# A change to a kernel

A Trainium2 kernel in raw Bass for eight cores. Each change is traced through the code before it is run; then its result is given, and at the end why.

## The inputs

From the reference program:

~~~python
kernel_name = 'mk_sandwich_d1_jaxref_2048_734a41'
def setup_inputs(seed: int = 0):
    np.random.seed(seed)
    _w = jnp.asarray
    def _L0_attn_setup():
        import jax, jax.numpy as jnp
        import numpy as np
        B, S, D, H = (2, 2048, 2048, 16)
        HD = D // H
        key = jax.random.key(seed)
        ks = jax.random.split(key, 5)
        scale = 0.02
        return {'hidden_states': jax.random.normal(ks[0], (B, S, D), dtype=jnp.float32), 'Wqkv_w': jax.random.normal(ks[1], (3 * D, D), dtype=jnp.float32) * scale, 'Wqkv_b': jax.random.normal(ks[2], (3 * D,), dtype=jnp.float32) * scale, 'out_w': jax.random.normal(ks[3], (D, D), dtype=jnp.float32) * scale, 'out_b': jax.random.normal(ks[4], (D,), dtype=jnp.float32) * scale}
    _L0_attn_in = _L0_attn_setup()
    def _L0_ffn_setup():
        import jax, jax.numpy as jnp
        import numpy as np
        LHS_BITS = 8
        RHS_BITS = 8
        def fake_quant(x, bits, axes):
            qmax = 2.0 ** (bits - 1) - 1.0
            amax = jnp.max(jnp.abs(x), axis=axes, keepdims=True)
            scale = jnp.where(amax > 0, amax / qmax, jnp.ones_like(amax))
            q = jnp.clip(jnp.round(x / scale), -qmax, qmax) * scale
            return x + jax.lax.stop_gradient(q - x)
        key = jax.random.key(seed)
        k1, k2, k3 = jax.random.split(key, 3)
        B, S, D, F = (4, 2048, 2048, 2048)
        x = jax.random.normal(k1, (B, S, D), dtype=jnp.float32)
        kernel = jax.random.normal(k2, (D, F), dtype=jnp.float32) * (1.0 / np.sqrt(D))
        bias = jax.random.normal(k3, (F,), dtype=jnp.float32) * 0.02
        return {'x': x, 'kernel': kernel, 'bias': bias}
    _L0_ffn_in = _L0_ffn_setup()
    _d = {
        "L0_attn_hidden_states": _L0_attn_in["hidden_states"],
        "L0_attn_Wqkv_w": _L0_attn_in["Wqkv_w"],
        "L0_attn_Wqkv_b": _L0_attn_in["Wqkv_b"],
        "L0_attn_out_w": _L0_attn_in["out_w"],
        "L0_attn_out_b": _L0_attn_in["out_b"],
        "L0_ffn_kernel": _L0_ffn_in["kernel"],
        "L0_ffn_bias": _L0_ffn_in["bias"],
    }
    _x0 = _d["L0_attn_hidden_states"]
    _d["L0_attn_hidden_states"] = jax.random.normal(jax.random.fold_in(jax.random.key(seed), 1), (4, 4096, 2048), dtype=_x0.dtype)
    del _x0
    return _d
~~~

## The kernel

This version passes the check below. Parts that the changes do not touch are left out, as marked.

~~~python
import numpy as np
from contextlib import ExitStack
import concourse.bass as bass
import concourse.mybir as mybir
from concourse.bass_utils import run_bass_kernel_spmd
F32 = mybir.dt.float32
BF16 = mybir.dt.bfloat16
I32 = mybir.dt.int32
AF = mybir.ActivationFunctionType
OP = mybir.AluOpType
AX = mybir.AxisListType.X
B, S, D, H, HD = 4, 4096, 2048, 16, 128
TA, TO = 4096, 2048
DC = 16
SMS = 0.08838834764831845
NCORE = 8
def v_group(t, vg):
    if vg >= 2:
        return 256 + 32 * (vg - 2) + t
    if t >= 16:
        return 224 + 16 * vg + t - 16
    return 4 * vg + t if t < 4 else 2 * t + vg
def v_count(n):
    return n if n < 32 else n - 192
Q0, K0 = 32, 96
G_CHUNKS = [3, 3, 3, 3, 2, 3, 3, 3, 3, 3, 3]
G_FIRST = [sum(G_CHUNKS[:g]) for g in range(11)]
NG = 11
DEN_G = 4
NT = 64
HEADROOM = 60.0
ROUND = 12582912.0
def build_program():
    nc = bass.Bass("TRN2", target_bir_lowering=False)
    x_in = nc.dram_tensor("x", [TA, D], F32, kind="ExternalInput").ap()
    wqk = nc.dram_tensor("wqk", [128, 32 * 2048], F32, kind="ExternalInput").ap()
    wv_d = nc.dram_tensor("wv", [128, 4 * 8192], F32, kind="ExternalInput").ap()
    wo_d = nc.dram_tensor("wo", [128, 16 * 2048], F32, kind="ExternalInput").ap()
    kern_d = nc.dram_tensor("kern", [128, 16 * 2048], F32, kind="ExternalInput").ap()
    kernT_d = nc.dram_tensor("kernT", [128, 16 * 2048], F32, kind="ExternalInput").ap()
    bqkv_d = nc.dram_tensor("bqkv", [128, 48], F32, kind="ExternalInput").ap()
    bvrow_d = nc.dram_tensor("bvrow", [1, 2048], F32, kind="ExternalInput").ap()
    obrow_d = nc.dram_tensor("obrow", [1, 2048], F32, kind="ExternalInput").ap()
    fbrow_d = nc.dram_tensor("fbrow", [1, 2048], F32, kind="ExternalInput").ap()
    out_d = nc.dram_tensor("out", [TO, D], F32, kind="ExternalOutput").ap()
    khh = nc.dram_tensor("khh", [H, 128, TA], BF16, kind="Internal").ap()
    vhh = nc.dram_tensor("vhh", [32, 128, 2048], BF16, kind="Internal").ap()
    qhh = nc.dram_tensor("qhh", [H, 128, TO], BF16, kind="Internal").ap()
    ctxh = nc.dram_tensor("ctxh", [H, 128, TO], BF16, kind="Internal").ap()
    sksh = nc.dram_tensor("sksh", [2048], F32, kind="Internal").ap()
    skrh = nc.dram_tensor("skrh", [2048], F32, kind="Internal").ap()
    nqh = nc.dram_tensor("nqh", [H, TO], BF16, kind="Internal").ap()
    mkh = nc.dram_tensor("mkh", [4, 32], F32, kind="Internal").ap()
    nch = nc.dram_tensor("nch", [H, TO], BF16, kind="Internal").ap()
    bqh = nc.dram_tensor("bqh", [1, 2048], BF16, kind="Internal").ap()
    ctx = ExitStack()
    E = ctx.enter_context
    def sem(name):
        return E(nc.semaphore(name))
    def pair(name):
        return [sem(name + "0"), sem(name + "1")]
    stage_end = sem("stage_end")
    bias_ld, fb_ld = sem("bias_ld"), sem("fb_ld")
    kt_ld, kt_max = pair("kt_ld"), sem("kt_max")
    skale_ok, skale_st = sem("skale_ok"), sem("skale_st")
    const_ok, fbias_ok, fbias_st = sem("const_ok"), sem("fbias_ok"), sem("fbias_st")
    x_ld = pair("x_ld")
    ln1_v, ln1_s, ident_ok = sem("ln1_v"), sem("ln1_s"), sem("ident_ok")
    h1t_mm, h1t_ev = sem("h1t_mm"), sem("h1t_ev")
    w_ld = pair("w_ld")
    wv0_ld = [sem("wv0_ld%d" % i) for i in range(4)]
    wv_ld = [None, sem("wv1_ld"), sem("wv2_ld"), sem("wv3_ld")]
    bv_ld = sem("bv_ld")
    proj_mm, proj_ev = sem("proj_mm"), sem("proj_ev")
    qk_st = [sem("qk_st%d" % i) for i in range(4)]
    v_st = pair("v_st")
    sq_ok, nrm_mm, nrm_ev = sem("sq_ok"), sem("nrm_mm"), sem("nrm_ev")
    nq_st, kmax_ok, mk_st, bnd_ld = pair("nq_st"), sem("kmax_ok"), sem("mk_st"), sem("bnd_ld")
    bnd_v, bnd_s, shift_ok, shift_st = sem("bnd_v"), sem("bnd_s"), sem("shift_ok"), sem("shift_st")
    sk_ld = sem("sk_ld")
    k_ld, v_ld, q_ld = pair("k_ld"), pair("v_ld"), pair("q_ld")
    kern_ld, kern_q = sem("kern_ld"), sem("kern_q")
    s_mm, p_exp, pv_mm, ctx_ev = sem("s_mm"), sem("p_exp"), sem("pv_mm"), sem("ctx_ev")
    acc_ok, den_ok, den_mm, den_ev = sem("acc_ok"), sem("den_ok"), sem("den_mm"), sem("den_ev")
    ctx_st = [sem("ctx_st%d" % i) for i in range(4)]
    wo_ld = [sem("wo_ld%d" % i) for i in range(4)]
    ob_ld, bq_ld, ct_ld = sem("ob_ld"), sem("bq_ld"), pair("ct_ld")
    xr_ld = [sem("xr_ld%d" % i) for i in range(4)]
    out_mm, ffn_mm, xqt_mm, xqt_ev = sem("out_mm"), sem("ffn_mm"), sem("xqt_mm"), sem("xqt_ev")
    var_ok, rstd_ok, nm_ok, t_ok = sem("var_ok"), sem("rstd_ok"), sem("nm_ok"), sem("t_ok")
    m3_ok, c_ok, inv_ok, cs_ok, q_ok = sem("m3_ok"), sem("c_ok"), sem("inv_ok"), sem("cs_ok"), sem("q_ok")
    z_ev, zs_ok, zr_ok, ab_ok, u_ok = sem("z_ev"), sem("zs_ok"), sem("zr_ok"), sem("ab_ok"), sem("u_ok")
    out_ok, out_st = sem("out_ok"), pair("out_st")
    ones_f = E(nc.sbuf_tensor("ones_f", [1, 128], F32))
    ones_rbf = E(nc.sbuf_tensor("ones_rbf", [1, 128], BF16))
    epsv = E(nc.sbuf_tensor("epsv", [128, 1], F32))
    bqkv = E(nc.sbuf_tensor("bqkv_sb", [128, 48], F32))
    smal = E(nc.sbuf_tensor("smal", [128, 16], F32))
    sm1 = E(nc.sbuf_tensor("sm1", [1, 16], F32))
    skT = E(nc.sbuf_tensor("skT", [128, 16], F32))
    skpT = E(nc.sbuf_tensor("skpT", [128, 16], F32))
    skrT = E(nc.sbuf_tensor("skrT", [128, 16], F32))
    onesm = E(nc.sbuf_tensor("onesm", [128, 128], BF16))
    ident = E(nc.sbuf_tensor("ident", [128, 128], BF16))
    st1 = ExitStack()
    A1 = st1.enter_context
    h1fm = A1(nc.sbuf_tensor("h1fm", [128, 16 * 4096], BF16))
    wvb = [A1(nc.sbuf_tensor("wvb0", [128, 8192], BF16)), A1(nc.sbuf_tensor("wvb1", [128, 8192], BF16))]
    wfc = [A1(nc.sbuf_tensor("wfc0", [128, 2048], BF16)), A1(nc.sbuf_tensor("wfc1", [128, 2048], BF16))]
    bvB = A1(nc.sbuf_tensor("bvB", [128, 2048], BF16))
    qk = [A1(nc.sbuf_tensor("qk%d" % i, [128, 512], BF16)) for i in range(4)]
    sq = [A1(nc.sbuf_tensor("sq%d" % i, [128, 512], BF16)) for i in range(4)]
    vst = [A1(nc.sbuf_tensor("vst0", [128, 512], BF16)), A1(nc.sbuf_tensor("vst1", [128, 512], BF16))]
    nqrow = [A1(nc.sbuf_tensor("nqrow0", [128, 512], BF16)), A1(nc.sbuf_tensor("nqrow1", [128, 512], BF16))]
    nk2 = A1(nc.sbuf_tensor("nk2", [128, 32], F32))
    bn1 = A1(nc.sbuf_tensor("bn1", [128, 24], F32))
    mv1 = [A1(nc.sbuf_tensor("mv10", [128, 2], F32)), A1(nc.sbuf_tensor("mv11", [128, 2], F32))]
    nm1 = [A1(nc.sbuf_tensor("nm10", [128, 1], F32)), A1(nc.sbuf_tensor("nm11", [128, 1], F32))]
    rs1 = [A1(nc.sbuf_tensor("rs10", [128, 2], F32)), A1(nc.sbuf_tensor("rs11", [128, 2], F32))]
    st1x = ExitStack()
    xst = [st1x.enter_context(nc.sbuf_tensor("xst0", [128, 2048], F32)),
           st1x.enter_context(nc.sbuf_tensor("xst1", [128, 2048], F32))]
    h1t = st1x.enter_context(nc.sbuf_tensor("h1t", [128, 2048], BF16))
    st1x.close()
    ktst = [A1(nc.sbuf_tensor("ktst0", [128, 2048], F32)), A1(nc.sbuf_tensor("ktst1", [128, 2048], F32))]
    fb_row, bq_row = ktst[0][0:1, :], ktst[1][0:1, 0:1024].bitcast(BF16)
    kmax = A1(nc.sbuf_tensor("kmax", [128, 9], F32))
    bndq = A1(nc.sbuf_tensor("bndq", [128, 256], BF16))
    bnd = A1(nc.sbuf_tensor("bnd", [128, 256], F32))
    shift = A1(nc.sbuf_tensor("shift", [128, 256], BF16))
    st1.close()
    ps3 = ExitStack()
    psS = [ps3.enter_context(nc.psum_tensor("psS0", [128, 1536], F32)),
           ps3.enter_context(nc.psum_tensor("psS1", [128, 1536], F32))]
    psO = [ps3.enter_context(nc.psum_tensor("psO0", [128, 512], F32)),
           ps3.enter_context(nc.psum_tensor("psO1", [128, 512], F32))]
    ps3.close()
    ps1 = ExitStack()
    psT = ps1.enter_context(nc.psum_tensor("psT", [128, 2048], BF16))
    psN = [ps1.enter_context(nc.psum_tensor("psN0", [128, 512], F32)),
           ps1.enter_context(nc.psum_tensor("psN1", [128, 512], F32))]
    ps1.close()
    psY = E(nc.psum_tensor("psY", [128, 2048], F32))
    ps4 = ExitStack()
    psQ = ps4.enter_context(nc.psum_tensor("psQ", [128, 2048], BF16))
    ps4.close()
    psF = E(nc.psum_tensor("psF", [128, 2048], F32))
    psB = [psF[:, k * 512:(k + 1) * 512] for k in range(4)]
    st3a = ExitStack()
    kq = st3a.enter_context(nc.sbuf_tensor("kq", [128, 16 * 2048], BF16))
    wob3 = st3a.enter_context(nc.sbuf_tensor("wob3", [128, 8192], BF16))
    ctxt0 = st3a.enter_context(nc.sbuf_tensor("ctxt0", [128, 2048], BF16))
    st3 = ExitStack()
    A3 = st3.enter_context
    Kh = [A3(nc.sbuf_tensor("Kh0", [128, 4096], BF16))]
    Vh = [A3(nc.sbuf_tensor("Vh0", [128, 4096], BF16))]
    Qh = [A3(nc.sbuf_tensor("Qh0", [128, 2048], BF16))]
    negc = [A3(nc.sbuf_tensor("negc0", [128, 2048], BF16))]
    SKb = A3(nc.sbuf_tensor("SKb", [128, 2048], F32))
    RSKb = A3(nc.sbuf_tensor("RSKb", [128, 2048], F32))
    kst = A3(nc.sbuf_tensor("kst0", [128, 2048], F32))
    Kh.append(A3(nc.sbuf_tensor("Kh1", [128, 4096], BF16)))
    Vh.append(A3(nc.sbuf_tensor("Vh1", [128, 4096], BF16)))
    Qh.append(A3(nc.sbuf_tensor("Qh1", [128, 2048], BF16)))
    negc.append(A3(nc.sbuf_tensor("negc1", [128, 2048], BF16)))
    P = [A3(nc.sbuf_tensor("P%d" % i, [128, 3072 if i < 5 else 1536], BF16)) for i in range(6)]
    acc = A3(nc.sbuf_tensor("acc", [128, 3072], BF16))
    acc2 = A3(nc.sbuf_tensor("acc2", [128, 1536], BF16))
    acc3 = A3(nc.sbuf_tensor("acc3", [128, 512], BF16))
    accb = A3(nc.sbuf_tensor("accb", [128, 512], BF16))
    ctxst = [A3(nc.sbuf_tensor("ctxst0", [128, 512], BF16)), A3(nc.sbuf_tensor("ctxst1", [128, 512], BF16))]
    rden = A3(nc.sbuf_tensor("rden", [128, 512], F32))
    st3.close()
    st4 = ExitStack()
    A4 = st4.enter_context
    wob = [A4(nc.sbuf_tensor("wob%d" % i, [128, 8192], BF16)) for i in range(3)] + [wob3]
    ctxt = [ctxt0, A4(nc.sbuf_tensor("ctxt1", [128, 2048], BF16))]
    xt = [A4(nc.sbuf_tensor("xt%d" % i, [128, 2048], BF16)) for i in range(4)]
    xc = A4(nc.sbuf_tensor("xc", [128, 2048], F32))
    xq = A4(nc.sbuf_tensor("xq", [128, 2048], BF16))
    xqT = A4(nc.sbuf_tensor("xqT", [128, 2048], BF16))
    zt = [A4(nc.sbuf_tensor("zt0", [128, 2048], F32)), A4(nc.sbuf_tensor("zt1", [128, 2048], F32))]
    zq = A4(nc.sbuf_tensor("zq", [128, 2048], BF16))
    bqB = A4(nc.sbuf_tensor("bqB", [128, 2048], BF16))
    obr = A4(nc.sbuf_tensor("obr", [128, 512], BF16))
    bnO = A4(nc.sbuf_tensor("bnO", [128, 24], F32))
    bnX = A4(nc.sbuf_tensor("bnX", [128, 24], F32))
    bnZ = A4(nc.sbuf_tensor("bnZ", [128, 24], F32))
    mvO = A4(nc.sbuf_tensor("mvO", [128, 2], F32))
    mvX = A4(nc.sbuf_tensor("mvX", [128, 2], F32))
    mvZ = A4(nc.sbuf_tensor("mvZ", [128, 2], F32))
    var2 = A4(nc.sbuf_tensor("var2", [128, 2], F32))
    rstd2 = A4(nc.sbuf_tensor("rstd2", [128, 2], F32))
    nm = A4(nc.sbuf_tensor("nm", [128, 1], F32))
    m3 = A4(nc.sbuf_tensor("m3", [128, 1], F32))
    r3 = A4(nc.sbuf_tensor("r3", [128, 2], F32))
    amax = A4(nc.sbuf_tensor("amax", [128, 2], F32))
    sx = [A4(nc.sbuf_tensor("sx0", [128, 1], F32)), A4(nc.sbuf_tensor("sx1", [128, 1], F32))]
    zmax = A4(nc.sbuf_tensor("zmax", [128, 8], F32))
    za = A4(nc.sbuf_tensor("za", [128, 1], F32))
    zb = A4(nc.sbuf_tensor("zb", [128, 1], F32))
    st4.close()
    st3a.close()
    def sync_program(e):
        def load_ctx(i):
            e.dma_start(ctxt[i % 2][:].rearrange("p (h t) -> p h t", h=H),
                        ctxh[:, :, i * 128:(i + 1) * 128].transpose([1, 0, 2])).then_inc(ct_ld[i % 2], 16)
        def store_out(j):
            e.wait_ge(out_ok, j + 1)
            e.dma_start(out_d[j * 128:(j + 1) * 128, :], zt[j % 2][:]).then_inc(out_st[j % 2], 16)
        def load_x(i):
            if i >= 2:
                e.wait_ge(ln1_s, i - 1)
            e.dma_start(xst[i % 2][:], x_in[i * 128:(i + 1) * 128, :]).then_inc(x_ld[i % 2], 16)
        def store_v(t, vg):
            m = v_count(v_group(t, vg))
            e.wait_ge(proj_ev, v_group(t, vg) + 1)
            e.dma_start(vhh[t][:, vg * 512:(vg + 1) * 512], vst[m % 2][:]).then_inc(v_st[m % 2], 16)
        def store_norms(head):
            e.wait_ge(nrm_ev, head + 1)
            e.dma_start(nqh[head:head + 1, :].rearrange("o (r f) -> (o r) f", r=4),
                        nqrow[head % 2][0:128:32, :]).then_inc(nq_st[head % 2], 16)
# ... lines 223 to 267 left out
        e.dma_start(sksh.rearrange("(c p) -> p c", p=128), skpT[:],
                    allow_slow_non_contiguous=True).then_inc(skale_st, 16)
        e.dma_start(skrh.rearrange("(c p) -> p c", p=128), skrT[:],
                    allow_slow_non_contiguous=True).then_inc(skale_st, 16)
        e.wait_ge(kmax_ok, 1)
        e.dma_start(mkh[:], nk2[0:128:32, :]).then_inc(mk_st, 16)
# ... lines 274 to 277 left out
        for head in range(H):
            e.dma_start(kmax[head * 8:(head + 1) * 8, 0:8].rearrange("p (r c) -> p r c", r=4),
                        mkh[:, 2 * head:2 * head + 2].partition_broadcast(8),
                        allow_slow_non_contiguous=True).then_inc(bnd_ld, 16)
        for t in range(16, 32):
            store_v(t, 0)
        e.wait_ge(fbias_ok, 1)
        e.dma_start(bqh[:], bq_row).then_inc(fbias_st, 16)
        e.wait_ge(shift_ok, 1)
        e.dma_start(nch.rearrange("h (b f) -> (h b) f", b=8), shift[:]).then_inc(shift_st, 16)
        for t in range(16, 32):
            store_v(t, 1)
# ... lines 290 to 301 left out
        def load_head(h):
            p = h % 2
            if h >= 2:
                e.wait_ge(pv_mm, 4 * NG * (h - 1))
            e.dma_start(Kh[p][:], khh[h][:, :]).then_inc(k_ld[p], 16)
            e.dma_start(Vh[p][:], vhh[:, :, h * 128:(h + 1) * 128].transpose([1, 0, 2])).then_inc(v_ld[p], 16)
            e.dma_start(Qh[p][:], qhh[h][:, :]).then_inc(q_ld[p], 16)
            e.dma_start(negc[p][0:96:32, :], nch[h:h + 1, :].broadcast_to([3, TO])).then_inc(q_ld[p], 16)
        load_head(0)
        e.dma_start(SKb[:], sksh.rearrange("(o f) -> o f", o=1).broadcast_to([128, 2048])).then_inc(sk_ld, 16)
        e.dma_start(RSKb[:], skrh.rearrange("(o f) -> o f", o=1).broadcast_to([128, 2048])).then_inc(sk_ld, 16)
        for t in range(NT):
            h, qt = t // 4, t % 4
            if t % 3 == 0 and t < 48:
                if t >= 3:
                    e.wait_ge(kern_q, t // 3)
                e.dma_start(kst[:], kern_d[:, t // 3 * 2048:(t // 3 + 1) * 2048]).then_inc(kern_ld, 16)
            if qt == 0 and h + 1 < H:
                load_head(h + 1)
            e.wait_ge(ctx_ev, t + 1)
            e.dma_start(ctxh[h, :, qt * 512:(qt + 1) * 512], ctxst[t % 2][:]).then_inc(ctx_st[qt], 16)
            if t == 60:
                e.wait_ge(ctx_st[0], 256)
                load_ctx(0)
        e.wait_ge(stage_end, 8)
        e.dma_start(bqB[:], bqh.broadcast_to([128, 2048])).then_inc(bq_ld, 16)
        for i in range(1, 16):
            if i % 4 == 0:
                e.wait_ge(ctx_st[i // 4], 256)
            if i >= 2:
                e.wait_ge(out_mm, 4 * (i - 1))
            load_ctx(i)
            if i >= 4:
                store_out(i - 4)
# ... lines 336 to 339 left out
    def gpsimd_program(e):
# ... lines 341 to 344 left out
        for k in range(4):
            e.dma_start(wvb[0][:, k * 2048:(k + 1) * 2048], wv_d[:, k * 2048:(k + 1) * 2048]).then_inc(wv0_ld[k], 16)
        e.dma_start(bvB[:], bvrow_d[:].broadcast_to([128, 2048])).then_inc(bv_ld, 16)
        e.wait_ge(x_ld[1], 32)
        e.dma_start(wvb[1][:], wv_d[:, 8192:16384]).then_inc(wv_ld[1], 16)
        e.wait_ge(x_ld[0], 16 * 7)
        for fc in range(32):
            if fc >= 2:
                e.wait_ge(proj_mm, Q0 + 4 * (fc - 1) if fc <= 17 else K0 + 8 * (fc - 17))
            e.dma_start(wfc[fc % 2][:], wqk[:, fc * 2048:(fc + 1) * 2048]).then_inc(w_ld[fc % 2], 16)
        e.wait_ge(proj_mm, v_group(31, 0) + 1)
# ... lines 356 to 361 left out
        def load_wo(fg):
            e.dma_start(wob[fg][:].rearrange("p (dc f) -> p dc f", dc=16),
                        wo_v[:, :, fg * 512:(fg + 1) * 512]).then_inc(wo_ld[fg], 16)
        load_wo(3)
        e.wait_ge(pv_mm, 4 * NG * 15)
        e.wait_ge(kern_q, 16)
        load_wo(0)
# ... lines 369 to 376 left out
    def tensor_program(e):
        def turn(i):
            e.wait_ge(ln1_s, i + 1)
            if i >= 1:
                e.wait_ge(h1t_ev, i)
            for dc in range(DC):
                tr = e.transpose(psT[:, dc * 128:(dc + 1) * 128], h1t[:, dc * 128:(dc + 1) * 128], ident[:])
            tr.then_inc(h1t_mm, 1)
        def project_v(t, vg):
            n = v_group(t, vg)
            e.wait_ge(h1t_ev, t + 1)
            if n >= 4:
                e.wait_ge(proj_ev, n - 3)
            for dc in range(DC):
                if n == 0 and dc % 4 == 0:
                    e.wait_ge(wv0_ld[dc // 4], 16)
                mm = e.matmul(psB[n % 4], h1fm[:, dc * 4096 + t * 128:dc * 4096 + (t + 1) * 128],
                              wvb[vg % 2][:, dc * 512:(dc + 1) * 512], start=(dc == 0), stop=(dc == DC - 1))
            mm.then_inc(proj_mm, 1)
        def project_qk(n, fc, tt):
            e.wait_ge(proj_ev, n - 3)
            for dc in range(DC):
                mm = e.matmul(psB[n % 4], wfc[fc % 2][:, dc * 128:(dc + 1) * 128],
                              h1fm[:, dc * 4096 + tt * 512:dc * 4096 + (tt + 1) * 512],
                              start=(dc == 0), stop=(dc == DC - 1))
            mm.then_inc(proj_mm, 1)
        def norms(u):
            e.wait_ge(sq_ok, u + 1)
            if u >= 2:
                e.wait_ge(nrm_ev, u - 1)
            for k in range(4):
                mm = e.matmul(psN[u % 2][32 * k:32 * k + 32, :], onesm[:, 0:32], sq[k][:],
                              start=True, stop=True, tile_position=(0, 32 * k), skip_group_check=True)
            mm.then_inc(nrm_mm, 1)
        e.wait_ge(ident_ok, 1)
        turn(0)
# ... lines 413 to 433 left out
        for fc in range(16):
            e.wait_ge(w_ld[fc % 2], 16 * (8 + fc // 2 + 1))
            if fc == 0:
                e.wait_ge(h1t_ev, 32)
            for half in range(2):
                for tt in range(4 * half, 4 * half + 4):
                    project_qk(K0 + 8 * fc + tt, fc, tt)
                norms(15 + 2 * fc + half)
        for t in range(16, 32):
            project_v(t, 0)
# ... lines 444 to 453 left out
        def values(n):
            t, g = n // NG, n % NG
            h = t // 4
            if g == 0:
                if t >= 2:
                    e.wait_ge(ctx_ev, t - 1)
                if t % 4 == 0:
                    e.wait_ge(v_ld[h % 2], 16 * (h // 2 + 1))
            for j in range(G_CHUNKS[g]):
                kc = G_FIRST[g] + j
                col = j * 512 + (G_CHUNKS[g - 1] * 512 if g % 2 else 0)
                mm = e.matmul(psO[t % 2][:], Vh[h % 2][:, kc * 128:(kc + 1) * 128], P[g // 2][:, col:col + 512],
                              start=(kc == 0), stop=(kc == 31), skip_group_check=True)
            mm.then_inc(pv_mm, 1)
        n = 0
        for t in range(NT):
            h, qt = t // 4, t % 4
            p = h % 2
            if qt == 0:
                e.wait_ge(k_ld[p], 16 * (h // 2 + 1))
                e.wait_ge(q_ld[p], 32 * (h // 2 + 1))
            for g in range(NG):
                if n >= 2:
                    e.wait_ge(p_exp, n - 1)
                if t >= 1 and g == DEN_G:
                    e.wait_ge(den_ok, t)
                    e.matmul(psS[n % 2][:, 1024:1536], onesm[:], accb[:], start=True, stop=True).then_inc(den_mm, 1)
                if t >= 1 and g == DEN_G + 2:
                    e.wait_ge(den_ev, t)
                for j in range(G_CHUNKS[g]):
                    r = 32 * j
                    e.matmul(psS[n % 2][:, j * 512:(j + 1) * 512], onesm[r:r + 1, :],
                             negc[p][r:r + 1, qt * 512:(qt + 1) * 512], start=True, stop=False)
                for j in range(G_CHUNKS[g]):
                    kc = G_FIRST[g] + j
                    mm = e.matmul(psS[n % 2][:, j * 512:(j + 1) * 512], Kh[p][:, kc * 128:(kc + 1) * 128],
                                  Qh[p][:, qt * 512:(qt + 1) * 512], start=False, stop=True)
                mm.then_inc(s_mm, 1)
                if n >= 2:
                    values(n - 2)
                n += 1
        e.wait_ge(p_exp, n)
        values(n - 2)
        values(n - 1)
        e.wait_ge(den_ok, NT)
        e.matmul(psS[0][:, 1024:1536], onesm[:], accb[:], start=True, stop=True).then_inc(den_mm, 1)
        e.drain().then_inc(stage_end, 1)
        e.wait_ge(stage_end, 8)
        e.wait_ge(ob_ld, 16)
        for i in range(18):
            if i < 16:
# ... lines 505 to 507 left out
                for fg in range(4):
                    r = 32 * fg
                    e.matmul(psY[:, fg * 512:(fg + 1) * 512], onesm[r:r + 1, :], obr[r:r + 1, :],
                             start=True, stop=False, tile_position=(r, 0))
                for fg in range(4):
                    e.wait_ge(wo_ld[fg], 16)
                    for dc in range(DC):
                        mm = e.matmul(psY[:, fg * 512:(fg + 1) * 512], ctxt[i % 2][:, dc * 128:(dc + 1) * 128],
                                      wob[fg][:, dc * 512:(dc + 1) * 512], start=False, stop=(dc == DC - 1))
                    mm.then_inc(out_mm, 1)
            if i >= 2:
                j = i - 2
                e.wait_ge(xqt_ev, 2 * (j + 1))
                for fg in range(4):
                    if j >= 1:
                        e.wait_ge(z_ev, 4 * (j - 1) + fg + 1)
                    for dc in range(DC):
                        mm = e.matmul(psF[:, fg * 512:(fg + 1) * 512], xqT[:, dc * 128:(dc + 1) * 128],
                                      kq[:, dc * 2048 + fg * 512:dc * 2048 + (fg + 1) * 512],
                                      start=(dc == 0), stop=(dc == DC - 1))
                    mm.then_inc(ffn_mm, 1)
            if 1 <= i <= 16:
                e.wait_ge(q_ok, i)
# ... lines 531 to 536 left out
    def vector_program(v):
# ... lines 538 to 540 left out
        v.memset(smal[:], 0.0)
        v.memset(onesm[:], 1.0)
        v.memset(sm1[:], 0.0).then_inc(const_ok, 1)
        def layer_norm(i):
            v.wait_ge(x_ld[i % 2], 16 * (i // 2 + 1))
            if i >= 2:
                v.wait_ge(ln1_s, i - 1)
            for c in range(4):
                v.bn_stats(bn1[:, c * 6:(c + 1) * 6], xst[i % 2][:, c * 512:(c + 1) * 512])
            v.drain()
            v.bn_aggr(mv1[i % 2][:], bn1[:])
            v.drain()
            v.tensor_scalar_mul(nm1[i % 2][:], mv1[i % 2][:, 0:1], -1.0).then_inc(ln1_v, 1)
            v.drain()
        def evict_v(t, vg):
            n = v_group(t, vg)
            m = v_count(n)
            if m >= 2:
                v.wait_ge(v_st[m % 2], 16 * (m // 2))
            v.wait_ge(proj_mm, n + 1)
            v.tensor_add(vst[m % 2][:], psB[n % 4], bvB[:, vg * 512:(vg + 1) * 512]).then_inc(proj_ev, 1)
        def evict_qk(n, fc):
            if n >= Q0 + 4:
                v.wait_ge(qk_st[n % 4], 16 * ((n - Q0) // 4))
            v.wait_ge(proj_mm, n + 1)
            if n % 4 == 0:
                v.drain()
            v.tensor_scalar(qk[n % 4][:], psB[n % 4], bqkv[:, fc:fc + 1], None, OP.add).then_inc(proj_ev, 1)
        def squares(u):
            if u >= 1:
                v.wait_ge(nrm_mm, u)
            v.drain()
            for k in range(4):
                sqr = v.tensor_mul(sq[k][:], qk[k][:], qk[k][:])
            sqr.then_inc(sq_ok, 1)
        def keep_norms(u):
            v.wait_ge(nrm_mm, u + 1)
            if u < 16:
                if u >= 2:
                    v.wait_ge(nq_st[u % 2], 16 * (u // 2))
                v.tensor_copy(nqrow[u % 2][:], psN[u % 2][:]).then_inc(nrm_ev, 1)
            else:
                v.reduce_max(nk2[:, u - 16:u - 15], psN[u % 2][:], axis=AX).then_inc(nrm_ev, 1)
        layer_norm(0)
# ... lines 585 to 610 left out
        for fc in range(16):
            for half in range(2):
                u = 16 + 2 * fc + half
                for tt in range(4 * half, 4 * half + 4):
                    evict_qk(K0 + 8 * fc + tt, 16 + fc)
                squares(u)
                keep_norms(u - 1)
            v.wait_ge(kt_ld[fc % 2], 16 * (fc // 2 + 1))
            v.reduce_max(skT[:, fc:fc + 1], ktst[fc % 2][:], axis=AX,
                         apply_absolute_value=True).then_inc(kt_max, 1)
        v.drain()
        v.tensor_scalar_max(skT[:], skT[:], 1e-30)
        v.drain()
        v.reciprocal(skrT[:], skT[:])
        v.drain()
        v.tensor_scalar_mul(skrT[:], skrT[:], 127.0)
# ... lines 627 to 631 left out
        v.wait_ge(fb_ld, 16)
        v.reduce_max(sm1[0:1, 0:1], fb_row, axis=AX, apply_absolute_value=True)
        v.drain()
        v.tensor_scalar(sm1[0:1, 1:2], sm1[0:1, 0:1], 1.0 / 127.0, 1e-30, OP.mult, OP.max)
        v.drain()
        v.reciprocal(sm1[0:1, 2:3], sm1[0:1, 1:2])
        v.drain()
        v.tensor_scalar(fb_row, fb_row, sm1[0:1, 2:3], None, OP.mult)
# ... lines 640 to 644 left out
        for t in range(19, 32):
            evict_v(t, 0)
            if t == 24:
                v.wait_ge(bnd_ld, 16 * 17)
                v.reduce_max(kmax[:, 8:9], kmax[:, 0:8], axis=AX)
                v.drain()
                v.tensor_scalar(bnd[:], bndq[:], kmax[:, 8:9], 1e-12, OP.mult, OP.max).then_inc(bnd_v, 1)
            if t == 28:
                v.wait_ge(bnd_s, 1)
# ... lines 654 to 661 left out
        v.wait_ge(sk_ld, 32)
        def quant_kernel(h, step):
            if step == 0:
                v.wait_ge(kern_ld, 16 * (h + 1))
                v.tensor_mul(kst[:], kst[:], RSKb[:])
                v.drain()
            elif step == 1:
                v.tensor_scalar(kst[:], kst[:], ROUND, ROUND, OP.add, OP.subtract)
                v.drain()
            elif step == 2:
                v.tensor_mul(kq[:, h * 2048:(h + 1) * 2048], kst[:], SKb[:]).then_inc(kern_q, 1)
        def normalise_context(t, slot):
            h, qt = t // 4, t % 4
            v.wait_ge(den_mm, t + 1)
            v.drain()
            v.tensor_copy(rden[:], psS[slot][:, 1024:1536]).then_inc(den_ev, 1)
            v.drain()
            v.reciprocal(rden[:], rden[:])
            v.wait_ge(pv_mm, NG * (t + 1))
            if t >= 2:
                v.wait_ge(ctx_st[(t - 2) % 4], 16 * ((t - 2) // 4 + 1))
            v.drain()
            v.tensor_mul(ctxst[t % 2][:], psO[t % 2][:], rden[:]).then_inc(ctx_ev, 1)
        for t in range(NT):
            n = t * NG
            if t >= 1:
                normalise_context(t - 1, (n + DEN_G) % 2)
            v.wait_ge(p_exp, n + 4)
            v.tensor_add(acc[:], P[0][:], P[1][:]).then_inc(acc_ok, 1)
            if t < 48:
                quant_kernel(t // 3, t % 3)
            v.wait_ge(p_exp, n + 6)
            v.drain()
            v.tensor_add(acc[:, 0:2560], acc[:, 0:2560], P[2][:, 0:2560]).then_inc(acc_ok, 1)
            v.wait_ge(p_exp, n + 8)
            v.drain()
            v.tensor_add(acc[:], acc[:], P[3][:]).then_inc(acc_ok, 1)
            v.wait_ge(p_exp, n + 10)
            v.drain()
            v.tensor_add(acc[:], acc[:], P[4][:]).then_inc(acc_ok, 1)
            v.drain()
            v.tensor_add(acc2[:], acc[:, 0:1536], acc[:, 1536:3072])
            v.wait_ge(p_exp, n + 11)
            v.drain()
            v.tensor_add(acc2[:], acc2[:], P[5][:]).then_inc(acc_ok, 1)
            v.drain()
            v.tensor_add(acc3[:], acc2[:, 0:512], acc2[:, 512:1024])
            v.drain()
            v.tensor_add(accb[:], acc3[:], acc2[:, 1024:1536]).then_inc(den_ok, 1)
        normalise_context(NT - 1, 0)
        v.drain().then_inc(stage_end, 1)
        v.wait_ge(stage_end, 8)
        v.memset(var2[:], 1.0)
        v.wait_ge(bq_ld, 16)
        def stats(into, of, c):
            return v.bn_stats(into[:, c * 6:(c + 1) * 6], of[:, c * 512:(c + 1) * 512])
        def project_stats(i, c):
            if i < 16:
                v.wait_ge(out_mm, 4 * i + c + 1)
                stats(bnO, psY, c)
        def relu_scale(j):
            v.drain()
            v.reduce_max(zmax[:, 4:5], zmax[:, 0:4], axis=AX)
            v.drain()
            v.tensor_scalar(zmax[:, 5:6], zmax[:, 4:5], 1.0 / 127.0, 1e-30, OP.mult, OP.max)
            v.drain()
            v.reciprocal(zmax[:, 6:7], zmax[:, 5:6]).then_inc(zs_ok, 1)
        def input_scale(j):
            v.wait_ge(c_ok, j + 1)
            v.reduce_max(amax[:, 0:1], xc[:], axis=AX, apply_absolute_value=True)
            v.drain()
            v.tensor_scalar(amax[:, 0:1], amax[:, 0:1], 1.0 / 127.0, 1e-30, OP.mult, OP.max)
            v.drain()
            v.reciprocal(amax[:, 1:2], amax[:, 0:1]).then_inc(inv_ok, 1)
            v.tensor_mul(sx[j % 2][:], amax[:, 0:1], r3[:, 1:2])
        def round_input(j):
            v.wait_ge(cs_ok, j + 1)
            if j >= 1:
                v.wait_ge(xqt_mm, 2 * j)
            v.tensor_scalar(xq[:], xc[:], ROUND, ROUND, OP.add, OP.subtract).then_inc(q_ok, 1)
        def round_output(j):
            v.wait_ge(zr_ok, j + 1)
            v.tensor_scalar(zq[:], zt[j % 2][:], ROUND, ROUND, OP.add, OP.subtract)
            v.drain()
            for c in range(4):
                stats(bnZ, zq, c)
        def variances(i):
            v.drain()
            if i < 16:
                v.bn_aggr(mvO[:], bnO[:])
            if i >= 3:
                v.bn_aggr(mvZ[:], bnZ[:])
            v.drain()
            if i < 16:
                v.tensor_copy(var2[:, 0:1], mvO[:, 1:2])
            if i >= 3:
                v.tensor_scalar(var2[:, 1:2], mvZ[:, 1:2], zmax[:, 5:6], zmax[:, 5:6], OP.mult, OP.mult)
            v.drain().then_inc(var_ok, 1)
        def evict_ffn(j, c):
            if 0 <= j < 16:
                z = zt[j % 2][:, c * 512:(c + 1) * 512]
                if j >= 2 and c == 0:
                    v.wait_ge(out_st[j % 2], 16 * (j // 2))
                v.wait_ge(ffn_mm, 4 * j + c + 1)
                v.scalar_tensor_tensor(z, psF[:, c * 512:(c + 1) * 512], sx[j % 2][:, 0:1],
                                       bqB[:, c * 512:(c + 1) * 512], OP.mult, OP.add).then_inc(z_ev, 1)
                v.drain()
                v.reduce_max(zmax[:, c:c + 1], z, axis=AX)
# ... lines 770 to 811 left out
    def scalar_program(s):
        h1fm_v = h1fm[:].rearrange("p (c t) -> p c t", c=16)
        def move_h1(i):
            s.wait_ge(h1t_mm, i + 1)
            s.activation(h1fm_v[:, :, i * 128:(i + 1) * 128], psT[:].rearrange("p (c t) -> p c t", c=16),
                         AF.Copy).then_inc(h1t_ev, 1)
        s.wait_ge(const_ok, 1)
        for i in range(33):
            if i >= 16:
                move_h1(i - 1)
            if i < 32:
# ... lines 823 to 825 left out
                s.drain()
                s.activation(rs[:, 0:1], rs[:, 0:1], AF.Exp, scale=-0.5)
                s.drain()
                s.activation(rs[:, 1:2], nm_i[:], AF.Identity, scale=rs[:, 0:1])
# ... lines 830 to 838 left out
        s.drain()
        s.activation(bnd[:], bnd[:], AF.Exp, scale=0.5).then_inc(bnd_s, 1)
        s.drain().then_inc(stage_end, 1)
        s.wait_ge(stage_end, 5)
        n = 0
        for t in range(NT):
            h, qt = t // 4, t % 4
            for g in range(NG):
                s.wait_ge(s_mm, n + 1)
                if t >= 1 and g in (0, 4, 6, 8, 10):
                    s.wait_ge(acc_ok, 5 * (t - 1) + (1 if g == 0 else g // 2))
                w = G_CHUNKS[g] * 512
                col = G_CHUNKS[g - 1] * 512 if g % 2 else 0
                s.activation(P[g // 2][:, col:col + w], psS[n % 2][:, 0:w], AF.Exp,
                             scale=SMS).then_inc(p_exp, 1)
                n += 1
        s.drain().then_inc(stage_end, 1)
        s.wait_ge(stage_end, 8)
        xqT_v = xqT[:].rearrange("p (k f) -> p k f", k=2)
        for i in range(19):
# ... lines 859 to 869 left out
            if i < 16 or j >= 0:
                s.wait_ge(var_ok, i + 1)
                s.activation(rstd2[:], var2[:], AF.Ln, bias=epsv[:, 0:1])
                s.drain()
                s.activation(rstd2[:], rstd2[:], AF.Exp, scale=-0.5).then_inc(rstd_ok, 1)
            if i < 16:
                s.wait_ge(nm_ok, i + 1)
# ... lines 877 to 880 left out
            if i < 16:
# ... lines 882 to 884 left out
                s.drain()
                s.activation(r3[:, 1:2], r3[:, 0:1], AF.Exp, scale=-0.5).then_inc(c_ok, 1)
    with nc.Block() as blk:
        @blk.sync
        def _(eng):
            sync_program(eng)
        @blk.gpsimd
        def _(eng):
            gpsimd_program(eng)
        @blk.tensor
        def _(eng):
            tensor_program(eng)
        @blk.vector
        def _(eng):
            vector_program(eng)
        @blk.scalar
        def _(eng):
            scalar_program(eng)
# ... lines 903 to 932 left out
def kernel(L0_attn_hidden_states, L0_attn_Wqkv_w, L0_attn_Wqkv_b,
# ... lines 934 to 941 left out
    for c in range(NCORE):
        seq, half = c // 2, c % 2
        own = x[seq, half * 2048:(half + 1) * 2048, :]
        par = x[seq, (1 - half) * 2048:(2 - half) * 2048, :]
# ... lines 946 to 952 left out
        seq, half = c // 2, c % 2
# ... lines 954 to 956 left out
~~~

## The check

Each version is built for the chip and then run in the instruction-level simulator with its race detector on. The run must end, and the outputs must be finite and agree with the reference within bounds. A version can fail by a data race, a semaphore race, a deadlock, NaN or inf, wrong values, a read of memory that it has not written, or a refusal by the build. The simulator fills memory that was never written with NaN and refuses most reads of bytes that still belong to an earlier tile.

## Change 1, to the kernel above

~~~diff
--- before.py
+++ after.py
@@ -23,10 +23,9 @@
 def v_count(n):
     return n if n < 32 else n - 192
 Q0, K0 = 32, 96
-G_CHUNKS = [3, 3, 3, 3, 2, 3, 3, 3, 3, 3, 3]
-G_FIRST = [sum(G_CHUNKS[:g]) for g in range(11)]
-NG = 11
-DEN_G = 4
+NG = 16
+NP = 8
+DEN_P = 4
 NT = 64
 HEADROOM = 60.0
 ROUND = 12582912.0
@@ -52,6 +51,7 @@
     nqh = nc.dram_tensor("nqh", [H, TO], BF16, kind="Internal").ap()
     mkh = nc.dram_tensor("mkh", [4, 32], F32, kind="Internal").ap()
     nch = nc.dram_tensor("nch", [H, TO], BF16, kind="Internal").ap()
+    rdh = nc.dram_tensor("rdh", [NT, 512], F32, kind="Internal").ap()
     bqh = nc.dram_tensor("bqh", [1, 2048], BF16, kind="Internal").ap()
     ctx = ExitStack()
     E = ctx.enter_context
@@ -81,7 +81,8 @@
     k_ld, v_ld, q_ld = pair("k_ld"), pair("v_ld"), pair("q_ld")
     kern_ld, kern_q = sem("kern_ld"), sem("kern_q")
     s_mm, p_exp, pv_mm, ctx_ev = sem("s_mm"), sem("p_exp"), sem("pv_mm"), sem("ctx_ev")
-    acc_ok, den_ok, den_mm, den_ev = sem("acc_ok"), sem("den_ok"), sem("den_mm"), sem("den_ev")
+    acc_ok, den_ok, den_mm = sem("acc_ok"), sem("den_ok"), sem("den_mm")
+    raw_ok, rd_ok, rd_st, rd_ld = sem("raw_ok"), sem("rd_ok"), sem("rd_st"), sem("rd_ld")
     ctx_st = [sem("ctx_st%d" % i) for i in range(4)]
     wo_ld = [sem("wo_ld%d" % i) for i in range(4)]
     ob_ld, bq_ld, ct_ld = sem("ob_ld"), sem("bq_ld"), pair("ct_ld")
@@ -130,8 +131,7 @@
     shift = A1(nc.sbuf_tensor("shift", [128, 256], BF16))
     st1.close()
     ps3 = ExitStack()
-    psS = [ps3.enter_context(nc.psum_tensor("psS0", [128, 1536], F32)),
-           ps3.enter_context(nc.psum_tensor("psS1", [128, 1536], F32))]
+    psS = [ps3.enter_context(nc.psum_tensor("psS%d" % i, [128, 1024], F32)) for i in range(3)]
     psO = [ps3.enter_context(nc.psum_tensor("psO0", [128, 512], F32)),
            ps3.enter_context(nc.psum_tensor("psO1", [128, 512], F32))]
     ps3.close()
@@ -163,13 +163,14 @@
     Vh.append(A3(nc.sbuf_tensor("Vh1", [128, 4096], BF16)))
     Qh.append(A3(nc.sbuf_tensor("Qh1", [128, 2048], BF16)))
     negc.append(A3(nc.sbuf_tensor("negc1", [128, 2048], BF16)))
-    P = [A3(nc.sbuf_tensor("P%d" % i, [128, 3072 if i < 5 else 1536], BF16)) for i in range(6)]
-    acc = A3(nc.sbuf_tensor("acc", [128, 3072], BF16))
-    acc2 = A3(nc.sbuf_tensor("acc2", [128, 1536], BF16))
-    acc3 = A3(nc.sbuf_tensor("acc3", [128, 512], BF16))
+    P = [A3(nc.sbuf_tensor("P%d" % i, [128, 2048], BF16)) for i in range(NP)]
+    acc = A3(nc.sbuf_tensor("acc", [128, 2048], BF16))
+    acc2 = A3(nc.sbuf_tensor("acc2", [128, 1024], BF16))
     accb = A3(nc.sbuf_tensor("accb", [128, 512], BF16))
     ctxst = [A3(nc.sbuf_tensor("ctxst0", [128, 512], BF16)), A3(nc.sbuf_tensor("ctxst1", [128, 512], BF16))]
-    rden = A3(nc.sbuf_tensor("rden", [128, 512], F32))
+    raw = [A3(nc.sbuf_tensor("raw0", [128, 512], F32)), A3(nc.sbuf_tensor("raw1", [128, 512], F32))]
+    rdT = [A3(nc.sbuf_tensor("rdT0", [128, 4], F32)), A3(nc.sbuf_tensor("rdT1", [128, 4], F32))]
+    rdB = [A3(nc.sbuf_tensor("rdB0", [128, 512], F32)), A3(nc.sbuf_tensor("rdB1", [128, 512], F32))]
     st3.close()
     st4 = ExitStack()
     A4 = st4.enter_context
@@ -306,7 +307,16 @@
             e.dma_start(Kh[p][:], khh[h][:, :]).then_inc(k_ld[p], 16)
             e.dma_start(Vh[p][:], vhh[:, :, h * 128:(h + 1) * 128].transpose([1, 0, 2])).then_inc(v_ld[p], 16)
             e.dma_start(Qh[p][:], qhh[h][:, :]).then_inc(q_ld[p], 16)
-            e.dma_start(negc[p][0:96:32, :], nch[h:h + 1, :].broadcast_to([3, TO])).then_inc(q_ld[p], 16)
+            e.dma_start(negc[p][0:128:32, :], nch[h:h + 1, :].broadcast_to([4, TO])).then_inc(q_ld[p], 16)
+        def spread_inverse(t):
+            e.wait_ge(rd_ok, t + 1)
+            e.dma_start(rdh[t].rearrange("(c p) -> p c", p=128), rdT[t % 2][:],
+                        allow_slow_non_contiguous=True).then_inc(rd_st, 16)
+            e.wait_ge(rd_st, 16 * (t + 1))
+            e.dma_start(rdB[t % 2][:], rdh[t:t + 1, :].broadcast_to([128, 512])).then_inc(rd_ld, 16)
+        def store_ctx(t):
+            e.wait_ge(ctx_ev, t + 1)
+            e.dma_start(ctxh[t // 4, :, t % 4 * 512:(t % 4 + 1) * 512], ctxst[t % 2][:]).then_inc(ctx_st[t % 4], 16)
         load_head(0)
         e.dma_start(SKb[:], sksh.rearrange("(o f) -> o f", o=1).broadcast_to([128, 2048])).then_inc(sk_ld, 16)
         e.dma_start(RSKb[:], skrh.rearrange("(o f) -> o f", o=1).broadcast_to([128, 2048])).then_inc(sk_ld, 16)
@@ -318,11 +328,14 @@
                 e.dma_start(kst[:], kern_d[:, t // 3 * 2048:(t // 3 + 1) * 2048]).then_inc(kern_ld, 16)
             if qt == 0 and h + 1 < H:
                 load_head(h + 1)
-            e.wait_ge(ctx_ev, t + 1)
-            e.dma_start(ctxh[h, :, qt * 512:(qt + 1) * 512], ctxst[t % 2][:]).then_inc(ctx_st[qt], 16)
-            if t == 60:
-                e.wait_ge(ctx_st[0], 256)
-                load_ctx(0)
+            if t >= 1:
+                spread_inverse(t - 1)
+            if t >= 2:
+                store_ctx(t - 2)
+        e.wait_ge(ctx_st[0], 256)
+        load_ctx(0)
+        store_ctx(NT - 2)
+        store_ctx(NT - 1)
         e.wait_ge(stage_end, 8)
         e.dma_start(bqB[:], bqh.broadcast_to([128, 2048])).then_inc(bq_ld, 16)
         for i in range(1, 16):
@@ -456,47 +469,64 @@
             h = t // 4
             if g == 0:
                 if t >= 2:
-                    e.wait_ge(ctx_ev, t - 1)
+                    e.wait_ge(rd_ok, t - 1)
                 if t % 4 == 0:
                     e.wait_ge(v_ld[h % 2], 16 * (h // 2 + 1))
-            for j in range(G_CHUNKS[g]):
-                kc = G_FIRST[g] + j
-                col = j * 512 + (G_CHUNKS[g - 1] * 512 if g % 2 else 0)
-                mm = e.matmul(psO[t % 2][:], Vh[h % 2][:, kc * 128:(kc + 1) * 128], P[g // 2][:, col:col + 512],
+            for j in range(2):
+                kc = 2 * g + j
+                mm = e.matmul(psO[t % 2][:], Vh[h % 2][:, kc * 128:(kc + 1) * 128],
+                              P[g // 2][:, g % 2 * 1024 + j * 512:g % 2 * 1024 + (j + 1) * 512],
                               start=(kc == 0), stop=(kc == 31), skip_group_check=True)
             mm.then_inc(pv_mm, 1)
-        n = 0
+        def scores(n):
+            t, g = n // NG, n % NG
+            p, qt = t // 4 % 2, t % 4
+            for j in range(2):
+                kc = 2 * g + j
+                mm = e.matmul(psS[n % 3][:, j * 512:(j + 1) * 512], Kh[p][:, kc * 128:(kc + 1) * 128],
+                              Qh[p][:, qt * 512:(qt + 1) * 512], start=False, stop=True)
+            mm.then_inc(s_mm, 1)
+        def shifts(n, half):
+            t = n // NG
+            p, qt = t // 4 % 2, t % 4
+            for j in range(2):
+                r = 64 * half + 32 * j
+                e.matmul(psS[n % 3][:, j * 512:(j + 1) * 512], onesm[r:r + 1, :],
+                         negc[p][r:r + 1, qt * 512:(qt + 1) * 512], start=True, stop=False,
+                         tile_position=(r, 0))
         for t in range(NT):
             h, qt = t // 4, t % 4
             p = h % 2
             if qt == 0:
                 e.wait_ge(k_ld[p], 16 * (h // 2 + 1))
                 e.wait_ge(q_ld[p], 32 * (h // 2 + 1))
-            for g in range(NG):
+            for m in range(NP):
+                n = t * NG + 2 * m
+                if t >= 1 and m == DEN_P:
+                    e.wait_ge(raw_ok, t)
+                    e.wait_ge(den_ok, t)
+                    for c in range(4):
+                        mm = e.matmul(psO[(t - 1) % 2][:, c:c + 1], accb[:, c * 128:(c + 1) * 128],
+                                      onesm[:, 0:1], start=True, stop=True, skip_group_check=True)
+                    mm.then_inc(den_mm, 1)
+                if n >= 4:
+                    e.wait_ge(p_exp, n - 2)
+                shifts(n, 0)
                 if n >= 2:
                     e.wait_ge(p_exp, n - 1)
-                if t >= 1 and g == DEN_G:
-                    e.wait_ge(den_ok, t)
-                    e.matmul(psS[n % 2][:, 1024:1536], onesm[:], accb[:], start=True, stop=True).then_inc(den_mm, 1)
-                if t >= 1 and g == DEN_G + 2:
-                    e.wait_ge(den_ev, t)
-                for j in range(G_CHUNKS[g]):
-                    r = 32 * j
-                    e.matmul(psS[n % 2][:, j * 512:(j + 1) * 512], onesm[r:r + 1, :],
-                             negc[p][r:r + 1, qt * 512:(qt + 1) * 512], start=True, stop=False)
-                for j in range(G_CHUNKS[g]):
-                    kc = G_FIRST[g] + j
-                    mm = e.matmul(psS[n % 2][:, j * 512:(j + 1) * 512], Kh[p][:, kc * 128:(kc + 1) * 128],
-                                  Qh[p][:, qt * 512:(qt + 1) * 512], start=False, stop=True)
-                mm.then_inc(s_mm, 1)
+                shifts(n + 1, 1)
+                scores(n)
+                scores(n + 1)
+                if n >= 4:
+                    values(n - 3)
                 if n >= 2:
                     values(n - 2)
-                n += 1
+        n = NT * NG
         e.wait_ge(p_exp, n)
-        values(n - 2)
-        values(n - 1)
+        for k in (3, 2, 1):
+            values(n - k)
         e.wait_ge(den_ok, NT)
-        e.matmul(psS[0][:, 1024:1536], onesm[:], accb[:], start=True, stop=True).then_inc(den_mm, 1)
+        e.matmul(psS[0][:, 0:512], onesm[:], accb[:], start=True, stop=True).then_inc(den_mm, 1)
         e.drain().then_inc(stage_end, 1)
         e.wait_ge(stage_end, 8)
         e.wait_ge(ob_ld, 16)
@@ -670,45 +700,48 @@
                 v.drain()
             elif step == 2:
                 v.tensor_mul(kq[:, h * 2048:(h + 1) * 2048], kst[:], SKb[:]).then_inc(kern_q, 1)
-        def normalise_context(t, slot):
-            h, qt = t // 4, t % 4
+        def keep_context(t):
+            v.wait_ge(pv_mm, NG * (t + 1))
+            v.tensor_copy(raw[t % 2][:], psO[t % 2][:]).then_inc(raw_ok, 1)
+        def invert_sums(t):
             v.wait_ge(den_mm, t + 1)
-            v.drain()
-            v.tensor_copy(rden[:], psS[slot][:, 1024:1536]).then_inc(den_ev, 1)
-            v.drain()
-            v.reciprocal(rden[:], rden[:])
-            v.wait_ge(pv_mm, NG * (t + 1))
+            v.reciprocal(rdT[t % 2][:], psO[t % 2][:, 0:4]).then_inc(rd_ok, 1)
+        def normalise_context(t):
+            v.wait_ge(rd_ld, 16 * (t + 1))
             if t >= 2:
                 v.wait_ge(ctx_st[(t - 2) % 4], 16 * ((t - 2) // 4 + 1))
             v.drain()
-            v.tensor_mul(ctxst[t % 2][:], psO[t % 2][:], rden[:]).then_inc(ctx_ev, 1)
+            v.tensor_mul(ctxst[t % 2][:], raw[t % 2][:], rdB[t % 2][:]).then_inc(ctx_ev, 1)
+            v.drain()
         for t in range(NT):
             n = t * NG
             if t >= 1:
-                normalise_context(t - 1, (n + DEN_G) % 2)
+                keep_context(t - 1)
             v.wait_ge(p_exp, n + 4)
             v.tensor_add(acc[:], P[0][:], P[1][:]).then_inc(acc_ok, 1)
-            if t < 48:
-                quant_kernel(t // 3, t % 3)
-            v.wait_ge(p_exp, n + 6)
-            v.drain()
-            v.tensor_add(acc[:, 0:2560], acc[:, 0:2560], P[2][:, 0:2560]).then_inc(acc_ok, 1)
-            v.wait_ge(p_exp, n + 8)
-            v.drain()
-            v.tensor_add(acc[:], acc[:], P[3][:]).then_inc(acc_ok, 1)
-            v.wait_ge(p_exp, n + 10)
-            v.drain()
-            v.tensor_add(acc[:], acc[:], P[4][:]).then_inc(acc_ok, 1)
-            v.drain()
-            v.tensor_add(acc2[:], acc[:, 0:1536], acc[:, 1536:3072])
-            v.wait_ge(p_exp, n + 11)
-            v.drain()
-            v.tensor_add(acc2[:], acc2[:], P[5][:]).then_inc(acc_ok, 1)
-            v.drain()
-            v.tensor_add(acc3[:], acc2[:, 0:512], acc2[:, 512:1024])
-            v.drain()
-            v.tensor_add(accb[:], acc3[:], acc2[:, 1024:1536]).then_inc(den_ok, 1)
-        normalise_context(NT - 1, 0)
+            if t >= 2:
+                normalise_context(t - 2)
+            for m in range(2, NP):
+                v.wait_ge(p_exp, n + 2 * m + 2)
+                v.drain()
+                v.tensor_add(acc[:], acc[:], P[m][:]).then_inc(acc_ok, 1)
+                if m == 2 and t < 48:
+                    quant_kernel(t // 3, t % 3)
+                if m == DEN_P and t >= 1:
+                    invert_sums(t - 1)
+            v.drain()
+            v.tensor_add(acc2[:], acc[:, 0:1024], acc[:, 1024:2048])
+            v.drain()
+            if t >= 1:
+                v.wait_ge(den_mm, t)
+            v.tensor_add(accb[:], acc2[:, 0:512], acc2[:, 512:1024]).then_inc(den_ok, 1)
+        normalise_context(NT - 2)
+        v.wait_ge(den_mm, NT)
+        v.reciprocal(rdB[(NT - 1) % 2][:], psS[0][:, 0:512])
+        v.wait_ge(pv_mm, NG * NT)
+        v.wait_ge(ctx_st[1], 256)
+        v.drain()
+        v.tensor_mul(ctxst[(NT - 1) % 2][:], psO[(NT - 1) % 2][:], rdB[(NT - 1) % 2][:]).then_inc(ctx_ev, 1)
         v.drain().then_inc(stage_end, 1)
         v.wait_ge(stage_end, 8)
         v.memset(var2[:], 1.0)
@@ -845,11 +878,9 @@
             h, qt = t // 4, t % 4
             for g in range(NG):
                 s.wait_ge(s_mm, n + 1)
-                if t >= 1 and g in (0, 4, 6, 8, 10):
-                    s.wait_ge(acc_ok, 5 * (t - 1) + (1 if g == 0 else g // 2))
-                w = G_CHUNKS[g] * 512
-                col = G_CHUNKS[g - 1] * 512 if g % 2 else 0
-                s.activation(P[g // 2][:, col:col + w], psS[n % 2][:, 0:w], AF.Exp,
+                if t >= 1 and g % 2 == 0 and g != 2:
+                    s.wait_ge(acc_ok, 7 * (t - 1) + max(1, g // 2))
+                s.activation(P[g // 2][:, g % 2 * 1024:(g % 2 + 1) * 1024], psS[n % 3][:], AF.Exp,
                              scale=SMS).then_inc(p_exp, 1)
                 n += 1
         s.drain().then_inc(stage_end, 1)
~~~

### Trace

**Step 1. The hunks, in order.**
- Constants: NG 11→16, NP=8, DEN_P=4; the chunk lists go.
- `rdh` [64,512] F32 in DRAM is added.
- `den_ev` goes; `raw_ok, rd_ok, rd_st, rd_ld` come.
- `psS` becomes three tensors of 1024 F32.
- `P` becomes 8×2048; `acc`, `acc2` shrink; `acc3`, `rden` go; `raw`, `rdT`, `rdB` come in pairs.
- Sync: `negc` gets four rows; `spread_inverse` and `store_ctx` are added, one and two tiles late.
- Tensor: `values`, `scores`, `shifts`, and a transposed denominator in `psO`.
- Vector: `keep_context`, `invert_sums`, a later `normalise_context`, a special last tile.
- Scalar: new `acc_ok` counts, `psS[n % 3]`.

**Step 2. Space.** PSUM: 3×4096 + 2×2048 = 16384 bytes, exactly eight banks; psS0 banks 0-1, psS1 2-3, psS2 4-5, psO 6 and 7. SBUF: st3a is 65536+16384+4096 = 86016. Up to negc1 and kst, st3 holds 16384+16384+8192+8192+3×8192 = 73728. Then P 32768, acc 4096, acc2 2048, accb 1024, ctxst 2048, raw 4096, rdT 64 if padded, rdB 4096: 50240. Constants come to about 1824. The sum is 211808. The Trainium skill's SBUF page leaves about 208 KiB = 212992. Margin a little over 1,000 bytes; it fits.

**Step 3. Is a psS buffer rewritten before its exp?** Score n uses psS[n%3], so exp n-3 must be done. n=0: buffers 0, 1, fresh. n=2: `shifts(2, 0)` uses fresh buffer 2; then `p_exp, n - 1` = 1 frees buffer 0 for score 3. n=4: p_exp≥2 frees buffer 1 and p_exp≥3 frees buffer 2. n=1022: 1020 and 1021, exps 1019 and 1020, which are exactly n-3 and (n+1)-3. Safe.

**Step 4. Are the row-tiled shifts legal?** `r = 64 * half + 32 * j` gives 0, 32, 64, 96, each into its own bank. `negc[p][0:128:32, :]` now fills rows 0, 32, 64, 96, and onesm is set on all 128 partitions. The stage 4 bias matmuls use the same tile positions. Each shift has M=128, so its start covers all quadrants of its bank, and the following score accumulates. Matmuls complete in program order by the TensorE page.

**Step 5. Does every value group run once, after its exp?** n=2: values(0). n=4: values(1), values(2). n=1022: 1019, 1020. The tail: 1021, 1022, 1023 after p_exp≥1024. Within the loop, values(n-2) needs p_exp≥n-1, which was waited. Total pv_mm is 1024 = NG·NT.

**Step 6. P overwrites.** `acc_ok` rises 7 per tile: 1 for P0+P1, then m=2..7 gives count 7t+m. Scalar at tile t waits 7(t-1)+max(1, g//2): g=0→1, 4→2, 14→7; g=2 writes P1, covered by count 1. The values reads of the previous tile precede score n on the tensor queue, and exp n waits `s_mm, n + 1`. Both readers are covered.

**Step 7. psO reuse.** In tile t at m=1, values(16t-1) finishes tile t-1. Vector's `keep_context(t-1)` waits pv_mm 16t, copies, raises raw_ok. At m=4 the tensor engine waits raw_ok t and den_ok t, then writes four columns of that bank. Do four starts in one bank destroy earlier columns? Start clears bits, not data, by the PSUM page, and nothing accumulates. `invert_sums(t-1)` waits den_mm t and raises rd_ok t. Values at tile t+1, g=0, waits rd_ok (t+1)-1 = t. No bank is shared by two engines at once.

**Step 8. Denominator layout.** Stationary `accb[:, c*128:(c+1)*128]` against a ones column puts query c·128+p at (p, c). `rdh[t].rearrange("(c p) -> p c")` returns it to linear order, and the broadcast gives rdB[p, q] = 1/den(q). The values match raw's columns.

**Step 9. DMA ring of inverses.** spread_inverse(t) overwrites rdB[t%2], last read by normalise(t-2). Sync ran store_ctx(t-2) at trip t, waiting ctx_ev t-1, before trip t+1 spreads t. Closed. rdT[t%2] is rewritten in vector tile t+1 after normalise(t-1) waited rd_ld 16t; that load was issued after rd_st≥16t, so the older store has read rdT. Could two loads share rd_ld in flight? rd_ok t+1 follows that same rd_ld 16t wait, so no. The sync queue waits rd_st before reading rdh, covering the DRAM read after write.

**Step 10. raw, accb, ctxst on Vector.** raw[(t-1)%2] is rewritten at tile t; its reader normalise(t-3) ran in tile t-1 and ends with a drain. Normalise drains before reading. accb waits den_mm t before its write. acc and acc2 have drains between each dependent pair, including after the m=2 quant step. ctxst waits the store two tiles back: for normalise(62), ctx_st[0]≥256, supplied by store_ctx(60) at trip 62.

**Step 11. Can the engines block each other?** Middle tile t=20: sync loads head 6 after pv_mm 16·20, reached in tensor tile 20 at m=1, whose head 5 was loaded at trip 16. Trip 20 then waits rd_ok 20, from vector tile 20 at m=4, and ctx_ev 19, from normalise(18) in that tile. normalise(18) needs spread(18) of trip 19, which needs rd_ok 19 from vector tile 19. At t=21 the kern load waits kern_q 7, from tile 20's step 2, and vector tile 21 takes step 0 only afterwards. Tensor at m=4 needs den_ok t from vector tile t-1, whose exps are all behind scores already issued by then. Every edge goes back.

**Step 12. Last tile.** spread stops at 62, store in the loop at 61. psS[0] was used by n=1023 (1023 mod 3 = 0), whose exp is under p_exp≥1024; then the final denominator overwrites it. den_mm reaches 63+1 = 64. Vector writes rdB[1], last read by normalise(61); ctx_st[1]≥256 needs store_ctx(61) at trip 63. A drain precedes the product. ctx_st[0]≥256 is met before `load_ctx(0)`, and stores 62 and 63 follow before stage 4.

**Step 13. Early wo loads.** `pv_mm, 4 * NG * 15` is now 960, the end of head 14; wob0 covers Kh0 and Vh0 only. The later gpsimd lines are left out.

**Step 14. Weighing.** No fault followed from the printed lines. The riskiest access is the denominator write into psO[(t-1)%2], closed by `e.wait_ge(raw_ok, t)` and, on its reuse, by `e.wait_ge(rd_ok, t - 1)`. Remaining doubt lies in the tight SBUF sum and the transitive rdT ordering. The forecast is a pass.

Verdict before the run: it passes the check (chance of passing: 86 in 100).

### Result

The version passed the check.

## Why change 1 passed

A near version failed with a data race:

~~~text
RaceCondition: Single-core race (core 0)
WRITE(ctxst1) without proper synchronization with prior op READ(ctxst1) that updates ctx_st1 to 256, but this WRITE only waited on ctx_st1 >= 240. The prior op is SDMA packets on HWDGE queue of SP (qSPDynamicHW) engines 0,1,2,3,4,5,6,7,8,9,10,11,12,13,14,15 (#677 on engine 0).
Prior Instruction I-1345 :  SP DMACopy out=[dt.bfloat16@ctxh_set+3932672:[[2048, 128], [1, 512]]] in=[dt.bfloat16@ctxst1_set:[[512, 128], [1, 512]]] queue=qSPDynamicHW mode=Copy oob_is_err=True cce_op=AluOpType.bypass single_packet=False ant_dge_precooked=True  update:S[ctx_st1]+=16
[cut]
~~~

From that version to this one:

~~~diff
--- before.py
+++ after.py
@@ -740,4 +740,5 @@
         v.reciprocal(rdB[(NT - 1) % 2][:], psS[0][:, 0:512])
         v.wait_ge(pv_mm, NG * NT)
+        v.wait_ge(ctx_st[1], 256)
         v.drain()
         v.tensor_mul(ctxst[(NT - 1) % 2][:], psO[(NT - 1) % 2][:], rdB[(NT - 1) % 2][:]).then_inc(ctx_ev, 1)
~~~

The riskiest place is the hand-written ending of the last tile. Tiles 2 to 62 get their `ctxst` wait inside `normalise_context`; tiles 0 and 1 write fresh slots and need none. Tile 63 is finished by separate lines, so each wait must be written again there.

Those lines overwrite `ctxst[1]`. Its previous reader is `store_ctx(61)`, the sixteenth DMA on `ctx_st[1]`, which takes that semaphore from 240 to 256. The last wait on `ctx_st[1]` made inside the function is by `normalise_context(59)`: 57 % 4 = 1 and 16 * (57 // 4 + 1) = 240. The call for 61 waits on `ctx_st[3]` and the call for 62 on `ctx_st[0]`.

The near version lacks `v.wait_ge(ctx_st[1], 256)`. Its message names the pair: a write of `ctxst1` that waited only for 240, against I-1345, the store reading it, which brings `ctx_st1` to 256. The other waits there, `den_mm` and `pv_mm`, are signalled by matmuls and do not show that this store has finished.

The rule comes from the message and the DMA page of the Trainium skill: of the values of its own semaphore, only the full count shows that a DMA's data is done. The added line supplies it. Sync meets it without a cycle, because `store_ctx(61)` is issued at trip 63 and needs `ctx_ev` 62, raised earlier by `normalise_context(61)`; `spread_inverse(62)`, ahead of it on that trip, needs `rd_ok` 63, also raised earlier, by `invert_sums(62)`.

The trace in hindsight. The forecast was right. Step 12 decided it: it states that `ctx_st[1]≥256` needs `store_ctx(61)` at trip 63, which is the order the near version lacked. It treated that wait mainly as something that might block, and step 14 named the `psO` denominator write as the riskiest access; the near run shows the `ctxst` guard to be a live one.

Recounted: 211808 bytes against about 208 KiB, 960 and 1024 for `pv_mm`, 64 for `den_mm`, and 256 for both `ctx_st[0]` and `ctx_st[1]`.

The pass settles, for the build and the simulator, the tight SBUF sum and the `rdT` ordering left open in step 14. Step 13 rested partly on left-out gpsimd lines. A run on the chip is not run.

To carry over. When the last trip of a buffer ring is moved out of the function that holds its waits, recompute which semaphore and full count its slot's previous DMA reader reaches, and check that the separate code waits for it.
